# A change to a kernel

A Trainium2 kernel in raw Bass. Each change is traced through the code before it is run; then its result is given, and at the end why.

## The inputs

From the reference program:

~~~python
kernel_name = 'mk_conv_preact_d2_conv_nchw256_f6e5a5'
~~~

The reference program's inputs, by name, type and shape:

~~~text
x: float32 [1, 256, 96, 96]
L0_conv_Wq: float32 [256, 256]
L0_conv_bq: float32 [256]
L0_conv_Wk: float32 [256, 256]
L0_conv_bk: float32 [256]
L0_conv_Wv: float32 [256, 256]
L0_conv_bv: float32 [256]
L1_conv_Wc: float32 [256, 256]
L1_conv_bc: float32 [256]
L1_conv_Woff: float32 [4, 2, 256]
L1_conv_boff: float32 [4, 2]
L1_conv_Wwt: float32 [4, 256]
L1_conv_bwt: float32 [4]
~~~

## The kernel

This version passes the check below. Parts that the changes do not touch are left out, as marked.

~~~python
import itertools
from contextlib import ExitStack
import numpy as np
import concourse.bass as bass
from concourse import mybir
F32 = mybir.dt.float32
BF16 = mybir.dt.bfloat16
F32R = mybir.dt.float32r
U32 = mybir.dt.uint32
ALU = mybir.AluOpType
ACT = mybir.ActivationFunctionType
AX_X = mybir.AxisListType.X
ds = bass.ds
P = 128
C, H, W = 256, 96, 96
HW = H * W
CB = C // P
NT = HW // P
# ... lines 19 to 21 left out
HEADS = 4
NFLOW = 3 * HEADS
NPROJ = C + NFLOW
LEVELS = 255.0
ROUND = 1.5 * 2.0 ** 23
CHUNK = 512
NCH = HW // CHUNK
# ... lines 29 to 96 left out
def build(nc, x, WqT, bq, WvT, bv, WpT, bp, out):
# ... lines 98 to 100 left out
    out_c = out.rearrange("a (t p) h w -> p (a t) (h w)", p=P)
    table = nc.dram_tensor("table", (HW + W, 2 * C), F32, kind="Internal").ap()
    with ExitStack() as ctx:
        def sb(name, shape, dt=F32):
            return ctx.enter_context(nc.sbuf_tensor(name, shape, dt))
        def sem(name):
            return ctx.enter_context(nc.semaphore(name))
        ps = ctx.enter_context(nc.psum_tensor("ps", [P, 8, CHUNK], F32))
        xs = sb("xs", [P, CB, HW])
        ident = sb("ident", [P, P])
# ... lines 111 to 138 left out
        with ExitStack() as c0:
# ... lines 140 to 149 left out
            early = sb0("early", [P, 4 * C])
# ... lines 151 to 160 left out
            with ExitStack() as c1:
# ... lines 162 to 213 left out
                with nc.Block(no_gpsimd_drain=True) as block:
                    @block.sync
                    def _(sp):
                        for t in range(CB):
                            first = 0
                            for i, n in enumerate(PIECES[t]):
                                here = slice(first * CHUNK, (first + n) * CHUNK)
                                sp.dma_start(xs[:, t, here], x_c[t][:, here]).then_inc(x_landed[t][i], 16)
                                first += n
                            if t == 0:
                                sp.dma_start(group[:, :], k_["group"]).then_inc(c_landed, 16)
                                sp.dma_start(wv[:, :, :], WvT.rearrange("(t p) n -> p t n", p=P)).then_inc(w_landed, 16)
                                sp.dma_start(column("bvp"), bv).then_inc(w_landed, 16)
                        sp.dma_start(ana[:, :, :], k_["ana"].bitcast(BF16)).then_inc(ana_landed, 16)
                        sp.dma_start(identb[:, :], k_["identb"].bitcast(BF16)).then_inc(bq_landed, 16)
                        sp.dma_start(wq[:, :, :], WqT.rearrange("(t p) n -> p t n", p=P)).then_inc(bq_landed, 16)
                        sp.dma_start(wp[:, :, :], WpT.rearrange("(t p) n -> p t n", p=P)).then_inc(bq_landed, 16)
                        sp.dma_start(pick, k_["pick"].bitcast(BF16)).then_inc(bq_landed, 16)
                        for r in range(3):
                            sp.dma_start(bq3[r:r + 1, :], bq.rearrange("(a n) -> a n", a=1)).then_inc(bq_landed, 16)
                        sp.dma_start(column("eye3")[0:3, :], k_["ident"][0:3, 0:3]).then_inc(bq_landed, 16)
                        sp.dma_start(ident[:, :], k_["ident"]).then_inc(bq_landed, 16)
                        sp.dma_start(sel, k_["sel"]).then_inc(sel_landed, 16)
                        sp.wait_ge(bq_landed, 16 * 9)
                        sp.wait_ge(ana_landed, 16)
                    @block.vector
                    def _(dve):
# ... lines 241 to 246 left out
                        def chunk_stats(t):
                            j = 0
                            for i, n in enumerate(PIECES[t]):
                                dve.wait_ge(x_landed[t][i], 16)
                                for _ in range(n):
                                    V.bn_stats(stats[:, t, j, :], xs[:, t, j * CHUNK:(j + 1) * CHUNK]).then_inc(stats_done, 1)
# ... lines 253 to 373 left out
                    def _(act):
                        S = nc.scalar
# ... lines 376 to 414 left out
                        def two_steps(t, pair):
                            nxt = (t, pair + 1) if pair + 1 < half else (t + 1, 0)
                            for u in range(2):
                                act.wait_ge(abs_free, t * NQ + 2 * pair + u + CB * NQ + 1)
# ... lines 419 to 428 left out
                    def _(pe):
                        T = nc.tensor
# ... lines 431 to 479 left out
                        def v_quarter(n, chunk, i):
                            if i == 0:
                                pe.wait_ge(v_free, n + 2)
                            h, kb = i // 2, i % 2
# ... lines 484 to 514 left out
            with ExitStack() as c3:
                SLOTS = 3
                stage_all = sb0("stage", [P, SLOTS, 4 * C])
                stage = [[stage_all[:, i, h * 2 * C:(h + 1) * 2 * C].rearrange("p (a c) -> p a c", a=2) for h in range(2)]
                         for i in range(SLOTS)]
                stats = sb0("stats1", [P, CB, NCH, 6])
                ones_row = sb0("ones_row", [P, P])
                bias_row = sb0("bias_row", [P, NPROJ])
                grid = sb0("grid", [P, NT, NFLOW])
# ... lines 524 to 526 left out
                LAG = 4
# ... lines 528 to 546 left out
                parts_ready = sem("parts_ready")
# ... lines 548 to 566 left out
                stored = [sem(f"stored{i}") for i in range(SLOTS)]
# ... lines 568 to 570 left out
                LATE_V = EARLY_V + STEP_V
# ... lines 572 to 575 left out
                def sb3(name, shape, dt=F32):
                    return c3.enter_context(nc.sbuf_tensor(name, shape, dt))
                QUAD = 4 * C
                FLOWS = slice(C, C + 2 * HEADS)
                HEADS_COLS = slice(C, NPROJ)
                PAIRS = NT // 2
                BY_HEAD = ((3, 3, 2, 2), (3, 2, 2, 2), (3, 3, 3, 3), (3, 3, 3, 2))
                def kind(t):
                    return t % 2 + (2 if t >= NT - 2 else 0)
                ON_DVE = [[(k, q) for k in range(HEADS) for q in range(n[k])] for n in BY_HEAD]
                ON_PE = [[(k, q) for k in range(HEADS) for q in range(4) if (k, q) not in mine] for mine in ON_DVE]
                ND = [len(mine) for mine in ON_DVE]
                NP = [len(mine) for mine in ON_PE]
                HALF = 5
                TURNS = []
                for t in range(NT + 1):
                    rest = [(t - 1, n) for n in range(HALF, ND[kind(t - 1)])] if t > 0 else []
                    first = [(t, n) for n in range(HALF)] if t < NT else []
                    both = itertools.zip_longest(rest, first)
                    TURNS.append([a for two in both for a in two if a is not None])
                PLACE = {a: i for i, a in enumerate(itertools.chain(*TURNS))}
                SIZES = [1, 3, 8] + [12] * 5
                MOST = max(SIZES)
                FIRST = [sum(SIZES[:g]) for g in range(len(SIZES))]
                assert sum(SIZES) == NT
                GROUP_OF = [g for g, n in enumerate(SIZES) for _ in range(n)]
                UP_FRONT = 3
                FLOWS_AHEAD = 20
                weights = sb3("weights", [P, NT, HEADS, 4])
                wsum = sb3("wsum", [P, NT])
                index = sb3("index", [P, NT, HEADS], U32)
                wps = sb3("wps", [P, CB, NPROJ])
                mg_wide = sb3("mg_wide", [P, CB, P])
                first_x = late_first[:, :].rearrange("p (c n) -> p c n", c=CB)
                bias = sb3("bias", [P, C])
                pos = sb3("pos", [P, MOST, NFLOW])
                low = sb3("low", [P, MOST, 2 * HEADS])
                base = sb3("base", [P, MOST, 2 * HEADS])
                off = sb3("off", [P, MOST, 2 * HEADS])
                row = sb3("row", [P, MOST, HEADS])
                tent = sb3("tent", [P, 2, MOST, 2 * HEADS])
                top = sb3("top", [P, MOST])
                expo = sb3("expo", [P, MOST, HEADS])
                total = sb3("total", [P, MOST])
                share = sb3("share", [P, MOST])
# ... lines 621 to 650 stand in the diff
                sample = [pick_mask[:, 0:CB * 2 * P].rearrange("p (c n) -> p c n", c=CB), sb3("sample1", [P, CB, 2 * P])[:, :, :]]
                grid_landed = sem("grid_landed")
                mean1_in = sem("mean1_in")
                mean1_out = sem("mean1_out")
                var1_in = sem("var1_in")
# ... lines 656 to 664 left out
                flow_psum = sem("flow_psum")
                flow_taken = sem("flow_taken")
                off_ready = sem("off_ready")
                index_ready = sem("index_ready")
                dist_ready = sem("dist_ready")
                tent_ready = sem("tent_ready")
# ... lines 671 to 688 stand in the diff
                def flow_bank(g):
                    return (1, 4, 5)[g] if g < UP_FRONT else 7
                def added_by(t, n):
                    return PLACE[t, n] + 1
                def last_of_head(t, k):
# ... lines 694 to 699 stand in the diff
                        sp.wait_ge(parts_ready, 2)
                        sp.dma_start(bias_row[:, :], bp.rearrange("(a n) -> a n", a=1).broadcast_to([P, NPROJ])).then_inc(grid_landed, 16)
                        sp.dma_start(grid[:, :, :], k_["grid"]).then_inc(grid_landed, 16)
                        sp.wait_ge(zeros_ready, 1)
                        sp.dma_start(table[0:W, 0:C], zeros).then_inc(edges_stored, 16)
                        sp.dma_start(table[HW:HW + W, C:2 * C], zeros).then_inc(edges_stored, 16)
                        def store(n):
                            u = n % SLOTS
                            for h in range(2):
                                sp.wait_ge(stage_ready, 2 * n + h + 1)
                                r = chunk_of(n) * CHUNK + h * 2 * P
                                sp.dma_start(table[r + W:r + W + 2 * P, 0:C].rearrange("(a p) c -> p a c", p=P),
                                             stage[u][h]).then_inc(stored[u], 16)
                                sp.dma_start(table[r:r + 2 * P, C:2 * C].rearrange("(a p) c -> p a c", p=P),
                                             stage[u][h]).then_inc(stored[u], 16)
                        for n in range(NCH):
                            store(n)
# ... lines 717 to 729 stand in the diff
                        def biased_grid():
                            pool.wait_ge(grid_landed, 32)
                            nc.gpsimd.tensor_scalar(bias_row[:, FLOWS], bias_row[:, FLOWS], W / (W - 1.0), 0.0, ALU.mult, ALU.add) \
                                .then_inc(bias_row_ready, 1)
                            pool.wait_ge(bias_row_ready, 1)
                            nc.gpsimd.tensor_tensor(grid[:, :, :], grid[:, :, :],
                                                    bias_row[:, None, HEADS_COLS].broadcast_to([P, NT, NFLOW]), ALU.add) \
                                .then_inc(grid_ready, 1)
                        for n in range(NCH + LAG):
                            if n + 2 < NCH:
                                pool.wait_ge(parts_ready, 2 * n + 2)
                                synthesis(n + 2)
                            if n == 2:
                                biased_grid()
                            if n < LAG:
                                continue
                            pool.wait_ge(y_ready, n - LAG + 1)
                            here = columns(n - LAG)
# ... lines 748 to 770 stand in the diff
                    @block.vector
                    def _(dve):
                        V = nc.vector
                        V.tensor_copy(coef[:, :], ps[0:STACK, 6, 0:CB * P]).then_inc(coef_ready, 1)
                        dve.wait_ge(summed, 1)
                        both = ps[0:STACK, 4, :].rearrange("p (a n) -> p a n", a=2)
                        link(dve, V.tensor_copy(stack[:, :, :], both))
                        r = slice(2 * ROWS, STACK)
# ... lines 779 to 819 left out
                        def stat(n):
                            for cb in range(CB):
                                dve.wait_ge(x1_ready, 2 * n + cb + 1)
                                V.bn_stats(stats[:, cb, n, :], xs[:, cb, columns(n)]).then_inc(stats1_done, 1)
# ... lines 824 to 841 left out
                        for t in range(CB):
                            dve.wait_ge(x1_ready, 2 * (NCH - 1) + t + 1)
                            V.bn_stats(stats[:, t, NCH - 1, :], xs[:, t, columns(NCH - 1)]).then_inc(stats1_done, 1)
# ... lines 845 to 855 left out
                        for t in range(CB):
                            V.tensor_scalar(first_x[:, t, :], xs[:, t, 0:P], column("mg")[:, t:t + 1], None,
# ... lines 858 to 860 left out
                        V.tensor_tensor(wps[:, :, HEADS_COLS], wp[:, :, HEADS_COLS],
                                        column("rstd1")[:, :, None].broadcast_to([P, CB, NFLOW]), ALU.mult).then_inc(wps_ready, 1)
# ... lines 863 to 869 left out
                        def locate(g):
                            n, t0 = SIZES[g], FIRST[g]
                            r = slice(0, n)
                            dve.wait_ge(flow_psum, t0 + n)
                            both = ps[:, flow_bank(g), 0:n * NFLOW].rearrange("p (t f) -> p t f", f=NFLOW)
                            V.tensor_tensor(pos[:, r, :], both, grid[:, t0:t0 + n, :], ALU.add).then_inc(flow_taken, 1)
                            dve.wait_ge(flow_taken, g + 1)
                            at = pos[:, r, 0:2 * HEADS]
                            below = mark(V.tensor_scalar(low[:, r, :], at, -0.5, 0.0, ALU.add, ALU.max))
# ... lines 879 to 883 left out
                            V.tensor_scalar(index[:, t0:t0 + n, :], row[:, r, :], float(W), None, ALU.add).then_inc(index_ready, 1)
                            V.tensor_tensor(off[:, r, :], low[:, r, :], at, ALU.subtract).then_inc(off_ready, 1)
                        def soften(g):
                            n = SIZES[g]
                            r = slice(0, n)
                            logit = pos[:, r, 2 * HEADS:NFLOW]
                            link(dve, V.tensor_reduce(top[:, r], logit, AX_X, ALU.max))
                            V.tensor_tensor(expo[:, r, :], logit, top[:, r, None].broadcast_to([P, n, HEADS]), ALU.subtract) \
                                .then_inc(expo_in, 1)
                        def weigh(g):
                            n, t0 = SIZES[g], FIRST[g]
                            r = slice(0, n)
# ... lines 896 to 898 left out
                            link(dve, V.tensor_tensor(expo[:, r, :], expo[:, r, :], share[:, r, None].broadcast_to([P, n, HEADS]),
# ... lines 900 to 904 left out
                            for i in range(2):
                                for j in range(2):
                                    ins = V.tensor_tensor(weights[:, t0:t0 + n, :, 2 * i + j], pairs_of(tent[:, i, r, :], 0),
                                                          wy[:, j, r, :], ALU.mult)
                            link(dve, ins)
                            V.tensor_reduce(wsum[:, t0:t0 + n], weights[:, t0:t0 + n, :, :].rearrange("p t k q -> p t (k q)"),
                                            AX_X, ALU.add).then_inc(weights_ready, 1)
                        to_all = ps[:, 2, None, HEADS_COLS]
                        def shift(a, b):
                            return V.tensor_tensor(grid[:, a:b, :], to_all.broadcast_to([P, b - a, NFLOW]), grid[:, a:b, :], ALU.add)
                        up_front = FIRST[UP_FRONT]
# ... lines 916 to 922 left out
                        for t in range(CB):
                            V.tensor_scalar(wps[:, t, 0:C], wp[:, t, 0:C], column("rstd1")[:, t:t + 1], None,
# ... lines 925 to 928 left out
                        link(dve, shift(up_front, NT))
                        locate(2)
                        soften(2)
                        weigh(2)
                        def add(t, n):
                            p, i = t // 2, t % 2
# ... lines 935 to 948 stand in the diff
                                V.tensor_scalar(to, corner, weight, None, ALU.mult).then_inc(added, 1)
                            else:
                                dve.wait_ge(added, added_by(t, n - 1))
                                V.scalar_tensor_tensor(to, corner, weight, ps[:, DVE_SUM, i * C:(i + 1) * C],
# ... lines 953 to 959 stand in the diff
                        def result(p):
                            dve.wait_ge(projected, p + 1)
                            here = xs[:, :, p * 2 * P:(p + 1) * 2 * P]
                            V.tensor_tensor(here, ps[:, PROJECT[p % 2], :].rearrange("p (c n) -> p c n", c=CB), here,
                                            ALU.add).then_inc(out_ready, 1)
                        for p in range(PAIRS):
                            for g in range(UP_FRONT, len(SIZES)):
                                if max(FIRST[g] // 2 - 4, 0) == p:
# ... lines 968 to 973 left out
                            if p == LAST:
                                result(p - 3)
                            for g in range(UP_FRONT, len(SIZES)):
                                if FIRST[g] // 2 - 3 == p:
# ... lines 978 to 981 left out
                            if p == LAST:
                                result(p - 2)
                            elif p >= 3:
                                result(p - 3)
                        for a in TURNS[NT]:
                            add(*a)
                        join(NT - 1)
                        result(LAST - 1)
                        for i in range(2):
                            dve.wait_ge(projected, LAST + 1 + i)
                            here = xs[:, :, (NT - 2 + i) * P:(NT - 1 + i) * P]
                            V.tensor_tensor(here, ps[:, LAST_PROJECT[i], 0:2 * P].rearrange("p (c n) -> p c n", c=CB), here,
                                            ALU.add).then_inc(out_ready, 1)
                    @block.scalar
                    def _(act):
                        S = nc.scalar
                        def v_out(i):
                            chunk, bank = LATE_V[i]
                            act.wait_ge(late_v_psum, i + 1)
                            S.activation(v[:, 1, chunk * CHUNK:(chunk + 1) * CHUNK], ps[:, bank, :], ACT.Identity,
                                         bias=column("bvp")[:, 1:2]).then_inc(late_v_out, 1)
                        def square(n, cb):
                            act.wait_ge(parts_ready, 2 * n + cb + 1)
                            if n >= 1:
                                act.wait_ge(s2_ready, 2 * (n - 1) + cb + 1)
                            S.activation(sq_ring[cb][:, :], ps[:, 2 * cb, :], ACT.Square, scale=1.0 / HW)
                            S.activation(ps[:, 2 * cb + 1, :], ps[:, 2 * cb + 1, :], ACT.Square, scale=1.0 / HW) \
                                .then_inc(sq_ready, 1)
                        def root(n, cb):
                            act.wait_ge(s2_ready, 2 * n + cb + 1)
                            S.activation(s2_ring[n % 2][cb][:, :], s2_ring[n % 2][cb][:, :], ACT.Sqrt).then_inc(root_ready, 1)
                        def mask_out(r):
                            act.wait_ge(m_turned, r + 1)
                            S.copy(mask[0:SPLITS * BLOCKS, :], ps[0:SPLITS * BLOCKS, 5, 0:CHUNK // 2].bitcast(BF16)) \
                                .then_inc(mask_ready, 1)
                        def fill(n):
                            act.wait_ge(max_done, 2 * (n - 1) + 1)
                            S.copy(ps[:, 4, :], bias_q[:, :]).then_inc(bias_filled, 1)
                        def leave(n, h):
                            act.wait_ge(x1_turned, 2 * n + h + 1)
                            if h == 0 and n >= SLOTS:
                                act.wait_ge(stored[n % SLOTS], 64 * (n // SLOTS))
                            S.copy(stage[n % SLOTS][h].rearrange("p a c -> p (a c)"), ps[:, 6 + h, :]).then_inc(stage_ready, 1)
                        act.wait_ge(bias_psum, 1)
                        S.copy(bias_q[:, :], ps[:, 1, :]).then_inc(bias_kept, 1)
# ... lines 1027 to 1055 left out
                        S.activation(column("std"), ps[:, 3, 0:2], ACT.Sqrt, bias=column("eps")).then_inc(std1_out, 1)
                        def tents(g):
                            r = slice(0, SIZES[g])
# ... lines 1059 to 1061 left out
                            S.activation(tent[:, 0, r, :], off[:, r, :], ACT.Abs).then_inc(dist_ready, 1)
                            S.activation(tent[:, 1, r, :], off[:, r, :], ACT.Abs, bias=column("one")).then_inc(dist_ready, 1)
                            act.wait_ge(expo_in, g + 1)
                            S.activation(expo[:, r, :], expo[:, r, :], ACT.Exp).then_inc(expo_out, 1)
                            act.wait_ge(dist_ready, 2 * g + 2)
                            S.activation(tent[:, :, r, :], tent[:, :, r, :], ACT.Relu, scale=-1.0, bias=column("one")) \
                                .then_inc(tent_ready, 1)
                        def diags(t):
# ... lines 1070 to 1076 stand in the diff
                        def diag_sums(t):
                            if t >= DIAGS:
                                act.wait_ge(projected, (t - DIAGS) // 2 + 1)
                            S.activation(diag_sum[t % DIAGS], ident[:, :], ACT.Copy, scale=wsum[:, t:t + 1]).then_inc(sum_ready, 1)
                        def keep(p):
                            act.wait_ge(turned, p + 1)
# ... lines 1083 to 1093 stand in the diff
                            if p + 1 < PAIRS:
                                for t in range(2 * p + 2, 2 * p + 4):
                                    diags(t)
                            if p >= 1:
                                keep(p - 1)
                                for t in range(2 * p - 2, 2 * p):
                                    diag_sums(t)
                        for t in range(NT - 2, NT):
                            diag_sums(t)
                        for i in range(2):
                            act.wait_ge(turned, LAST + 1 + i)
                            if i == 0:
                                act.wait_ge(projected, LAST - 1)
                            S.copy(sample[LAST % 2][:, :, i * P:(i + 1) * P],
                                   ps[:, LAST_TURNED[i], 0:2 * P].rearrange("p (c n) -> p c n", c=CB)).then_inc(sample_ready, 1)
                    @block.tensor
                    def _(pe):
                        T = nc.tensor
                        def v_unit(i):
                            chunk, bank = LATE_V[i]
                            if i >= 2:
                                pe.wait_ge(late_v_out, i - 1)
                            for kb in range(CB):
                                m = T.matmul(ps[:, bank, :], wvs[:, kb, P:2 * P], xs[:, kb, chunk * CHUNK:(chunk + 1) * CHUNK],
                                             start=kb == 0, stop=kb == CB - 1)
                            m.then_inc(late_v_psum, 1)
                        def bias_rows(bank):
                            return T.matmul(ps[:, bank, :].rearrange("p (a c) -> p a c", a=2), ones[:, :],
                                            bqs[:, None, :].broadcast_to([P, 2, C]), start=True, stop=True)
                        def parts(n):
# ... lines 1124 to 1126 left out
                            for cb in range(CB):
                                if n >= 1:
                                    pe.wait_ge(s2_ready, 2 * (n - 1) + cb + 1)
                                for i in range(2):
                                    m = T.matmul(ps[:, 2 * cb + i, :], stack[:, i, cb * P:(cb + 1) * P], syn_ring[n % 2],
                                                 start=True, stop=True)
                                m.then_inc(parts_ready, 1)
                        def queries(n, h):
# ... lines 1135 to 1141 left out
                            for i in range(2 * h, 2 * h + 2):
                                o = ps[:, 4 + h, (i % 2) * C:(i % 2 + 1) * C]
                                for kb in range(CB):
                                    m = T.matmul(o, s2_ring[n % 2][kb][:, i * P:(i + 1) * P], wq[:, kb, :], start=False,
                                                 stop=kb == CB - 1, skip_group_check=True)
                            m.then_inc(q_ready, 1)
                        def mask_turn(r):
                            pe.wait_ge(m_ready, r + 1)
                            o = ps[0:SPLITS * BLOCKS, 5, 0:CHUNK // 2].bitcast(BF16)
                            for i in range(TPC):
                                m = T.transpose(o[:, i * P:(i + 1) * P], m_p[:, i, :, :].rearrange("p s b -> p (s b)"), identb[:, :])
                            m.then_inc(m_turned, 1)
                        def spread(n):
# ... lines 1155 to 1159 left out
                            elif n >= 2:
                                pe.wait_ge(stage_ready, 2 * (n - 2) + 2)
                            elif n == 1:
                                pe.wait_ge(y_ready, 1)
                            elif n == 0:
                                pe.wait_ge(late_v_out, len(LATE_V))
                            for cb in range(CB):
                                m = T.matmul(ps[:, spread_banks(n)[cb], :], pick[:, n % 3, cb * P:(cb + 1) * P], mask,
                                             start=True, stop=True)
                            m.then_inc(mask_psum, 1)
                        def turn(n):
# ... lines 1171 to 1173 left out
                            for h in range(2):
                                if n >= NCH - LAG - 1:
                                    pe.wait_ge(stage_ready, 2 * (n - 1) + h + 1)
                                for a in range(2):
                                    for cb in range(CB):
                                        at = chunk_of(n) * CHUNK + (2 * h + a) * P
                                        m = T.transpose(ps[:, 6 + h, a * C + cb * P:a * C + (cb + 1) * P],
                                                        xs[:, cb, at:at + P], ident[:, :])
# ... lines 1182 to 1185 left out
                        for i in range(2):
                            m = T.matmul(ps[0:STACK, 4, i * C:(i + 1) * C], sel[:, i, :], coef[:, :], start=True, stop=True)
# ... lines 1188 to 1193 left out
                        for n in range(NCH):
# ... lines 1195 to 1198 left out
                            elif n < len(STEP_V):
# ... lines 1200 to 1212 left out
                            spread(n)
                        for n in range(NCH - LAG, NCH):
                            turn(n)
                        pe.wait_ge(mean1_in, CB)
                        T.matmul(ps[:, 0, 0:2], group[:, :], column("mv").rearrange("p (t k) -> p k t", k=2)[:, 0, :],
# ... lines 1218 to 1223 stand in the diff
                            if i == 0 and g >= UP_FRONT:
                                if g == UP_FRONT:
# ... lines 1226 to 1235 stand in the diff
                                m = T.matmul(o, mg_wide[:, kb, :], wps[:, kb, cols], start=kb == 0, stop=kb == CB - 1 and not row)
                            if row:
                                m = T.matmul(o, ones_row[0:1, :], bias_row[0:1, cols], start=False, stop=True)
                            m.then_inc(bias_out, 1)
                        pe.wait_ge(first_ready, CB)
                        pe.wait_ge(wps_ready, 1)
                        for kb in range(CB):
                            m = T.matmul(ps[:, flow_bank(0), 0:NFLOW], first_x[:, kb, :], wps[:, kb, HEADS_COLS], start=kb == 0,
                                         stop=kb == CB - 1)
                        m.then_inc(flow_psum, 1)
                        pe.wait_ge(wide_ready, 1 + CB)
                        broadcast_bias(HEADS_COLS, 2, False)
                        pe.wait_ge(x1_ready, 2 * NCH)
                        for t in range(1, FLOWS_AHEAD):
                            flows(t)
                            if t == FIRST[1] + SIZES[1] - 1:
# ... lines 1252 to 1291 stand in the diff
                                pe.wait_ge(sample_ready, LAST - 1)
                            for cb in range(CB):
                                m = T.transpose(ps[:, LAST_TURNED[i], cb * P:(cb + 1) * P], sums[LAST % 2][:, i, cb * P:(cb + 1) * P],
                                                ident[:, :])
                            m.then_inc(turned, 1)
                        def last_project(i):
                            pe.wait_ge(sample_ready, LAST + 1 + i)
                            if i == 0:
                                pe.wait_ge(out_ready, LAST - 1)
                                pe.wait_ge(sum_ready, NT)
                            else:
                                pe.wait_ge(flow_taken, len(SIZES))
                            for cb in range(CB):
                                o = ps[:, LAST_PROJECT[i], cb * P:(cb + 1) * P]
                                for kb in range(CB):
                                    T.matmul(o, wps[:, kb, cb * P:(cb + 1) * P], sample[LAST % 2][:, kb, i * P:(i + 1) * P],
                                             start=kb == 0, stop=False)
                                m = T.matmul(o, bias[:, cb * P:(cb + 1) * P], diag_sum[(NT - 2 + i) % DIAGS], start=False, stop=True)
# ... lines 1310 to 1332 stand in the diff
def kernel(**inputs):
    import concourse.bacc as _bacc
    from concourse import mybir as _mybir
    from concourse.bass_utils import run_bass_kernel_spmd as _run
    g = {n: np.asarray(a) for n, a in inputs.items()}
    laid = {
        "x": g["x"],
        "WqT": g["L0_conv_Wq"].T, "bq": g["L0_conv_bq"],
        "WvT": g["L0_conv_Wv"].T, "bv": g["L0_conv_bv"].reshape(CB, P).T,
        "WpT": np.concatenate([g["L1_conv_Wc"], g["L1_conv_Woff"].reshape(2 * HEADS, C), g["L1_conv_Wwt"]]).T,
# ... lines 1343 to 1346 left out
    for name, a in laid.items():
        a = np.ascontiguousarray(a)
        arrays[f"in_{name}_dram"] = a
        args.append(nc.dram_tensor(f"in_{name}_dram", a.shape, _mybir.dt.from_np(a.dtype), kind="ExternalInput").ap())
    args.append(nc.dram_tensor("out_0_dram", (1, C, H, W), _mybir.dt.from_np(np.dtype("float32")),
                               kind="ExternalOutput").ap())
# ... lines 1353 to 1355 left out
~~~

## The check

Each version is built for the chip and then run in the instruction-level simulator with its race detector on. The run must end, and the outputs must be finite and agree with the reference within bounds. A version can fail by a data race, a semaphore race, a deadlock, NaN or inf, wrong values, a read of memory that it has not written, or a refusal by the build. The simulator fills memory that was never written with NaN and refuses most reads of bytes that still belong to an earlier tile. The race detector takes semaphore waits and drains, with what follows from them, as order. Queue order serves between TensorE's matmuls and transposes, except in the row-tile case below; on another engine it does not order a compute instruction's write after an earlier compute instruction's read, whatever the distance. It also counts as data races, when nothing orders them, two engines on one PSUM bank and 32-partition quadrant, reads included; two matmuls from different row tiles of one tiling mode into one bank and quadrant; and two Pool instructions in which different Q7 cores both read or both write the same 16 partitions, the cores being counted from each operand's start partition. A wait on an engine's compute instruction covers its earlier compute instructions. Most reads of SBUF or PSUM bytes last written under another tensor's name are refused, padding included.

## Change 1, to the kernel above

~~~diff
--- before.py
+++ after.py
@@ -621,30 +621,20 @@
                 wy = sb3("wy", [P, 2, MOST, HEADS])
                 DIAGS = 4
                 assert max(NP) < 8
-                MORE = 3
-                more = sb3("more", [P, MORE, QUAD])
                 v_flat = v[:, :, :].rearrange("p c n -> p (c n)")
                 places = [v_flat[:, i * QUAD:(i + 1) * QUAD] for i in range(CB * HW // QUAD)]
-                places += [stage_all[:, i, :] for i in range(SLOTS)] + [more[:, i, :] for i in range(MORE)] + [early[:, :]]
-                DONE_PAIRS = QUAD // (2 * P)
-                DONE_GROUPS = PAIRS // DONE_PAIRS
-                places += [xs[:, cb, i * QUAD:(i + 1) * QUAD] for i in range(DONE_GROUPS) for cb in range(CB)]
-                FIRST_DONE = len(places) - DONE_GROUPS * CB
-                JOINS = [2 * DONE_PAIRS * i + 22 for i in range(DONE_GROUPS)]
-                turn_of = list(range(DIAGS, FIRST_DONE))
-                uses = [0] * len(places)
-                held_by = [None] * len(places)
-                place_of, use_of, earlier = {}, {}, {}
-                for t in range(NT):
-                    if t in JOINS:
-                        i = FIRST_DONE + JOINS.index(t) * CB
-                        turn_of[0:0] = range(i, i + CB)
-                    for k in range(HEADS):
-                        a = turn_of.pop(0)
-                        turn_of.append(a)
-                        uses[a] += 1
-                        place_of[t, k], use_of[t, k], earlier[t, k] = a, uses[a], held_by[a]
-                        held_by[a] = (t, k)
+                places += [stage_all[:, i, :] for i in range(2)]
+                RING = 4
+                assert len(places) == DIAGS + RING * HEADS
+                def place_of(t, k):
+                    return DIAGS + t % RING * HEADS + k
+                def use_of(t):
+                    return t // RING + 1
+                ROLLED = (FIRST[5] - FLOWS_AHEAD) // 2
+                NO_FLOWS = (NT - FLOWS_AHEAD) // 2
+                assert (ROLLED - FIRST[4] // 2 + FLOWS_AHEAD // 2) % (MOST // 2) == 0 and ROLLED % 2 == 0 and NO_FLOWS % 2 == 0
+                ahead = [sb3(f"ahead{i}", [P, CB, 2 * P])[:, :, :] for i in range(2)]
+                ahead_ready = sem("ahead_ready")
                 diag = [[a[:, n * P:(n + 1) * P] for n in range(max(NP))] for a in places[:DIAGS]]
                 diag_sum = [a[:, 7 * P:8 * P] for a in places[:DIAGS]]
                 sums = [wq[:, :, :], wvs[:, :, :]]
@@ -671,18 +661,17 @@
                 expo_in = sem("expo_in")
                 expo_out = sem("expo_out")
                 weights_ready = sem("weights_ready")
-                landed = {i: sem(f"landed{i}") for i in range(len(places)) if uses[i]}
+                landed = {i: sem(f"landed{i}") for i in range(DIAGS, len(places))}
                 added = sem("added")
                 diag_ready = sem("diag_ready")
                 sum_ready = sem("sum_ready")
-                combined = sem("combined")
+                used = sem("used")
                 joined = sem("joined")
                 turned = sem("turned")
                 sample_ready = sem("sample_ready")
                 projected = sem("projected")
                 out_ready = sem("out_ready")
-                written = [sem(f"written{i}") for i in range(DONE_GROUPS)]
-                more_filled = sem("more_filled")
+                written = sem("written")
                 PE_SUM, DVE_SUM, TURNED, PROJECT = (0, 1), 2, (3, 4), (5, 6)
                 LAST = PAIRS - 1
                 LAST_TURNED, LAST_PROJECT = (TURNED[LAST % 2], PE_SUM[0]), (PROJECT[LAST % 2], 7)
@@ -694,6 +683,8 @@
                     return max(n for n, (head, _) in enumerate(ON_DVE[kind(t)]) if head == k)
                 def diags_by(t):
                     return sum(NP[kind(i)] for i in range(t + 1))
+                def used_by(t, k):
+                    return t * HEADS + k + 1
                 with nc.Block(no_gpsimd_drain=True) as block:
                     @block.sync
                     def _(sp):
@@ -717,13 +708,12 @@
                         for p in range(LAST):
                             sp.wait_ge(out_ready, p + 1)
                             sp.dma_start(out_c[:, :, p * 2 * P:(p + 1) * 2 * P], xs[:, :, p * 2 * P:(p + 1) * 2 * P]) \
-                                .then_inc(written[p // DONE_PAIRS], 16)
+                                .then_inc(written, 16)
                         for i in range(2):
                             sp.wait_ge(out_ready, LAST + 1 + i)
                             here = slice((NT - 2 + i) * P, (NT - 1 + i) * P)
-                            sp.dma_start(out_c[:, :, here], xs[:, :, here]).then_inc(written[LAST // DONE_PAIRS], 16)
-                        for i in range(DONE_GROUPS):
-                            sp.wait_ge(written[i], 16 * (DONE_PAIRS + (i == LAST // DONE_PAIRS)))
+                            sp.dma_start(out_c[:, :, here], xs[:, :, here]).then_inc(written, 16)
+                        sp.wait_ge(written, 16 * (PAIRS + 1))
                     @block.gpsimd
                     def _(pool):
                         nc.gpsimd.memset(zeros, 0.0).then_inc(zeros_ready, 1)
@@ -748,23 +738,17 @@
                             for cb in range(CB):
                                 nc.gpsimd.tensor_tensor(xs[:, cb, here], xs[:, cb, here], v[:, cb, here], ALU.add) \
                                     .then_inc(x1_ready, 1)
-                        nc.gpsimd.memset(more[:, :, :], 0.0).then_inc(more_filled, 1)
-                        pool.wait_ge(parts_ready, 2 * NCH)
-                        nc.gpsimd.memset(early[:, :], 0.0).then_inc(more_filled, 1)
                         for u in range(len(stored)):
                             pool.wait_ge(stored[u], 64 * (NCH // len(stored)))
                         pool.wait_ge(edges_stored, 32)
-                        pool.wait_ge(more_filled, 2)
                         for t in range(NT):
                             if t in FIRST:
                                 pool.wait_ge(index_ready, GROUP_OF[t] + 1)
                             for k in range(HEADS):
-                                a = place_of[t, k]
-                                if earlier[t, k]:
-                                    pool.wait_ge(added, added_by(earlier[t, k][0], last_of_head(*earlier[t, k])))
-                                    pool.wait_ge(combined, earlier[t, k][0] + 1)
-                                elif a >= FIRST_DONE:
-                                    pool.wait_ge(written[(a - FIRST_DONE) // CB], 16 * DONE_PAIRS)
+                                a = place_of(t, k)
+                                if t >= RING:
+                                    pool.wait_ge(added, added_by(t - RING, last_of_head(t - RING, k)))
+                                    pool.wait_ge(used, used_by(t - RING, k))
                                 nc.gpsimd.indirect_dma_start(places[a], None, table,
                                                              bass.IndirectOffsetOnAxis(ap=index[:, t, k:k + 1], axis=0)) \
                                     .then_inc(landed[a], 16)
@@ -935,14 +919,14 @@
                             mine = ON_DVE[kind(t)]
                             k, q = mine[n]
                             if n == 0 or mine[n - 1][0] != k:
-                                dve.wait_ge(landed[place_of[t, k]], 16 * use_of[t, k])
+                                dve.wait_ge(landed[place_of(t, k)], 16 * use_of(t))
                             if n == len(mine) - 1:
                                 if p >= 2:
                                     dve.wait_ge(turned, p - 1)
                                 to = sums[p % 2][:, i, :]
                             else:
                                 to = ps[:, DVE_SUM, i * C:(i + 1) * C]
-                            corner, weight = places[place_of[t, k]][:, q * C:(q + 1) * C], weights[:, t, k, q:q + 1]
+                            corner, weight = places[place_of(t, k)][:, q * C:(q + 1) * C], weights[:, t, k, q:q + 1]
                             if n == 0:
                                 if p >= 1:
                                     dve.wait_ge(added, added_by(t - 2, ND[kind(t - 2)] - 1))
@@ -953,7 +937,7 @@
                                                        ALU.mult, ALU.add).then_inc(added, 1)
                         def join(t):
                             p, i = t // 2, t % 2
-                            dve.wait_ge(combined, t + 1)
+                            dve.wait_ge(used, used_by(t, HEADS - 1))
                             dve.wait_ge(added, added_by(t, ND[kind(t)] - 1))
                             V.tensor_tensor(sums[p % 2][:, i, :], ps[:, PE_SUM[i], 0:C], sums[p % 2][:, i, :], ALU.add) \
                                 .then_inc(joined, 1)
@@ -1070,7 +1054,7 @@
                             if t in FIRST:
                                 act.wait_ge(weights_ready, GROUP_OF[t] + 1)
                             if t >= DIAGS:
-                                act.wait_ge(combined, t - DIAGS + 1)
+                                act.wait_ge(used, used_by(t - DIAGS, HEADS - 1))
                             for n, (k, q) in enumerate(ON_PE[kind(t)]):
                                 S.activation(diag[t % DIAGS][n], ident[:, :], ACT.Copy, scale=weights[:, t, k, q:q + 1]) \
                                     .then_inc(diag_ready, 1)
@@ -1083,11 +1067,18 @@
                             if p >= 2:
                                 act.wait_ge(projected, p - 1)
                             S.copy(sample[p % 2].rearrange("p c n -> p (c n)"), ps[:, TURNED[p % 2], :]).then_inc(sample_ready, 1)
+                        def fetch(p):
+                            if p - 2 >= ROLLED:
+                                act.wait_ge(flow_psum, 2 * (p - 1) + FLOWS_AHEAD)
+                            t = 2 * p + FLOWS_AHEAD
+                            S.copy(ahead[p % 2], xs[:, :, t * P:(t + 2) * P]).then_inc(ahead_ready, 1)
                         for g in range(UP_FRONT):
                             tents(g)
                             if g < 2:
                                 diags(g)
                         for p in range(PAIRS):
+                            if ROLLED <= p + 1 < NO_FLOWS:
+                                fetch(p + 1)
                             for g in range(UP_FRONT, len(SIZES)):
                                 if max(FIRST[g] // 2 - 4, 0) == p:
                                     tents(g)
@@ -1218,6 +1209,10 @@
                                  start=True, stop=True).then_inc(mean1_out, 1)
                         pe.wait_ge(var1_in, 1)
                         T.matmul(ps[:, 3, 0:2], group[:, :], column("e"), start=True, stop=True).then_inc(var1_out, 1)
+                        def flow_of(tile, bank, place):
+                            for kb in range(CB):
+                                m = T.matmul(ps[:, bank, place], tile[:, kb, :], wps[:, kb, C:NPROJ], start=kb == 0, stop=kb == CB - 1)
+                            m.then_inc(flow_psum, 1)
                         def flows(t):
                             g = GROUP_OF[t]
                             i = t - FIRST[g]
@@ -1226,10 +1221,7 @@
                                     pe.wait_ge(stage_ready, 2 * NCH)
                                 else:
                                     pe.wait_ge(flow_taken, g)
-                            for kb in range(CB):
-                                m = T.matmul(ps[:, flow_bank(g), i * NFLOW:(i + 1) * NFLOW], xs[:, kb, t * P:(t + 1) * P],
-                                             wps[:, kb, C:NPROJ], start=kb == 0, stop=kb == CB - 1)
-                            m.then_inc(flow_psum, 1)
+                            flow_of(xs[:, :, t * P:(t + 1) * P], flow_bank(g), slice(i * NFLOW, (i + 1) * NFLOW))
                         def broadcast_bias(cols, bank, row):
                             o = ps[:, bank, cols]
                             for kb in range(CB):
@@ -1252,40 +1244,45 @@
                                 pe.wait_ge(wps_ready, 1 + CB)
                                 pe.wait_ge(bias_row_ready, 1)
                                 broadcast_bias(slice(0, C), 3, True)
-                        def combine(t):
-                            i = t % 2
-                            pe.wait_ge(diag_ready, diags_by(t))
-                            if t >= 2:
-                                pe.wait_ge(joined, t - 1)
-                            mine = ON_PE[kind(t)]
+                        NP_PAIR = NP[0] + NP[1]
+                        def combine(at, u, i, mine, first=False):
+                            pe.wait_ge(diag_ready, at(NP_PAIR, len(mine) if i == 0 else NP_PAIR - NP[1] + len(mine)))
+                            if not first:
+                                pe.wait_ge(joined, at(2, i - 1))
                             for n, (k, q) in enumerate(mine):
+                                a = place_of(2 * u + i, k)
                                 if n == 0 or mine[n - 1][0] != k:
-                                    pe.wait_ge(landed[place_of[t, k]], 16 * use_of[t, k])
-                                m = T.matmul(ps[:, PE_SUM[i], 0:C], diag[t % DIAGS][n], places[place_of[t, k]][:, q * C:(q + 1) * C],
+                                    pe.wait_ge(landed[a], at(8, 16 - 8 * u))
+                                m = T.matmul(ps[:, PE_SUM[i], 0:C], diag[2 * u + i][n], places[a][:, q * C:(q + 1) * C],
                                              start=n == 0, stop=n == len(mine) - 1)
-                            m.then_inc(combined, 1)
-                        def transpose(p):
-                            pe.wait_ge(joined, 2 * p + 2)
-                            if p >= 2:
-                                pe.wait_ge(sample_ready, p - 1)
+                                if n == len(mine) - 1 or mine[n + 1][0] != k:
+                                    m.then_inc(used, 1)
+                        def transpose(at, u, full=True):
+                            pe.wait_ge(joined, at(2, 2))
+                            if full:
+                                pe.wait_ge(sample_ready, at(1, -1))
                             for i in range(2):
                                 for cb in range(CB):
                                     a = cb * 2 * P + i * P
-                                    m = T.transpose(ps[:, TURNED[p % 2], a:a + P], sums[p % 2][:, i, cb * P:(cb + 1) * P], ident[:, :])
+                                    m = T.transpose(ps[:, TURNED[u], a:a + P], sums[u][:, i, cb * P:(cb + 1) * P], ident[:, :])
                             m.then_inc(turned, 1)
-                        def project(p):
-                            pe.wait_ge(sample_ready, p + 1)
-                            if p >= 2:
-                                pe.wait_ge(out_ready, p - 1)
-                            pe.wait_ge(sum_ready, 2 * p + 2)
+                        def project(at, u, full=True):
+                            pe.wait_ge(sample_ready, at(1, 1))
+                            if full:
+                                pe.wait_ge(out_ready, at(1, -1))
+                            pe.wait_ge(sum_ready, at(2, 2))
                             for cb in range(CB):
-                                o = ps[:, PROJECT[p % 2], cb * 2 * P:(cb + 1) * 2 * P]
+                                o = ps[:, PROJECT[u], cb * 2 * P:(cb + 1) * 2 * P]
                                 for kb in range(CB):
-                                    T.matmul(o, wps[:, kb, cb * P:(cb + 1) * P], sample[p % 2][:, kb, :], start=kb == 0, stop=False)
+                                    T.matmul(o, wps[:, kb, cb * P:(cb + 1) * P], sample[u][:, kb, :], start=kb == 0, stop=False)
                                 for i in range(2):
                                     m = T.matmul(o[:, i * P:(i + 1) * P], bias[:, cb * P:(cb + 1) * P],
-                                                 diag_sum[(2 * p + i) % DIAGS], start=False, stop=i == 1)
+                                                 diag_sum[2 * u + i], start=False, stop=i == 1)
                             m.then_inc(projected, 1)
+                        def pair(p):
+                            return lambda a, b: a * p + b
+                        def back(at, n):
+                            return lambda a, b: at(a, b - a * n)
                         def last_transpose(i):
                             pe.wait_ge(joined, NT - 1 + i)
                             if i == 0:
@@ -1310,23 +1307,45 @@
                             m.then_inc(projected, 1)
                         pe.wait_ge(bias_ready, 1)
                         pe.wait_ge(wps_ready, 1 + CB)
-                        for p in range(LAST):
-                            combine(2 * p)
-                            if p >= 3:
-                                project(p - 3)
-                            combine(2 * p + 1)
-                            if p == LAST - 1:
-                                project(p - 2)
-                            for t in range(2 * p + FLOWS_AHEAD, min(2 * p + FLOWS_AHEAD + 2, NT)):
-                                flows(t)
-                            if p >= 1:
-                                transpose(p - 1)
-                        combine(NT - 2)
-                        project(LAST - 2)
-                        transpose(LAST - 1)
-                        combine(NT - 1)
+                        def one_pair(at, u, make_flows, p=None):
+                            early_on = p is not None and p < 5
+                            combine(at, u, 0, ON_PE[0], first=p == 0)
+                            if p is None or p >= 3:
+                                project(back(at, 3), 1 - u, full=not early_on)
+                            combine(at, u, 1, ON_PE[1], first=p == 0)
+                            make_flows()
+                            if p is None or p >= 1:
+                                transpose(back(at, 1), 1 - u, full=not (p is not None and p < 3))
+                        for p in range(ROLLED):
+                            t = 2 * p + FLOWS_AHEAD
+                            one_pair(pair(p), p % 2, lambda: [flows(t + i) for i in range(2)], p)
+                        with pe.Fori(0, (NO_FLOWS - ROLLED) // (MOST // 2)) as turn_of_group:
+                            with pe.Fori(0, MOST // 4) as two:
+                                for u in range(2):
+                                    def at(a, b):
+                                        return turn_of_group * (a * MOST // 2) + two * (2 * a) + (a * (ROLLED + u) + b)
+                                    def later_flows():
+                                        if u == 0:
+                                            pe.wait_ge(flow_taken, turn_of_group + 5)
+                                        pe.wait_ge(ahead_ready, at(1, 1 - ROLLED))
+                                        for i in range(2):
+                                            flow_of(ahead[u][:, :, i * P:(i + 1) * P], flow_bank(5),
+                                                    ds(two * (4 * NFLOW) + (2 * u + i) * NFLOW, NFLOW))
+                                    one_pair(at, u, later_flows)
+                        with pe.Fori(0, (LAST - 1 - NO_FLOWS) // 2) as two:
+                            for u in range(2):
+                                def at(a, b):
+                                    return two * (2 * a) + (a * (NO_FLOWS + u) + b)
+                                one_pair(at, u, lambda: None)
+                        now = pair(LAST - 1)
+                        one_pair(now, 0, lambda: project(back(now, 2), 0))
+                        now = pair(LAST)
+                        combine(now, 1, 0, ON_PE[2])
+                        project(back(now, 2), 1)
+                        transpose(back(now, 1), 0)
+                        combine(now, 1, 1, ON_PE[3])
                         last_transpose(0)
-                        project(LAST - 1)
+                        project(back(now, 1), 0)
                         last_project(0)
                         last_transpose(1)
                         last_project(1)
~~~

### Trace

1. Hunks in order.
 - Places: `more`, the `early` place and the xs places go. 18 v places plus 2 stage places remain, with `place_of`, `use_of`, `ROLLED`, `NO_FLOWS`, `ahead` and `ahead_ready`.
 - Semaphores: `combined` becomes `used`, the `written` list becomes one, `more_filled` goes, `landed` covers places 4 to 19.
 - `used_by` is new. Sync counts all stores on `written`.
 - Pool: memsets go; indirect loads wait on `added` and `used`.
 - Vector: `add` and `join` use the new names.
 - Scalar: `diags` waits on `used`; `fetch` copies xs into `ahead`.
 - Tensor: `flow_of`; `combine`, `transpose` and `project` take an affine `at` and a parity `u`; `pe.Fori` loops replace most of the unrolled loop.

2. Constants. HW = 9216, NT = 72, PAIRS = 36, LAST = 35, QUAD = 1024. v holds 18432 fp32 per partition, so 18 places, plus 2 is 20 = 4 + 4·4, and the assert holds. FIRST = 0, 1, 4, 12, 24, 36, 48, 60. ROLLED = (36−20)/2 = 8 and NO_FLOWS = 26. The second assert has (8−12+10) % 6 = 0 with 8 and 26 even. SBUF use falls: `more` was 12 KiB per partition, the two `ahead` tiles are 2 KiB each.

3. Ring reuse. Does Pool overwrite a place still read? At t = 4, head 0 takes place 4 again after `added_by(0, last_of_head(0, 0))` and `used_by(0, 0)` = 1. PE increments `used` where `n == len(mine) - 1 or mine[n + 1][0] != k`, once per head with a PE corner. No BY_HEAD entry is 4, so every head has one and each tile gives 4. The wait covers the reads by PE and by Vector.

4. First fill of the places. The stage places follow the `stored` waits (64·6 each). The v places were read by Pool's adds into xs, and `index_ready` follows `flow_psum`, behind PE's `pe.wait_ge(x1_ready, 2 * NCH)` for all but the first tile. For tile 0, PE waits `first_ready`, made from Vector work after the stats and their `x1_ready` waits for the last chunk. That closes the order of v against the loads.

5. `landed` in the loops. For pair p with u = p % 2, `at(8, 16 - 8 * u)` gives 8p + 16 − 8u. Pair 0: 16; pair 1: 16; pair 9: 80. `16 * use_of(t)` for t = 18 is 16·5 = 80. Agreed.

6. The first Fori. Its value is a(6g + 2·two + 8 + u) + b, with 3 × 3 × 2 trips, so pairs 8 to 25. The second covers 26 to 33 in 4 × 2 trips; 34 and 35 are written out. Every pair occurs once.

7. `fetch`. Act iteration p calls `fetch(p + 1)`, for pairs 8 to 25. PE waits `at(1, 1 - ROLLED)`: 1 at pair 8, 18 at pair 25. Is `ahead[0]` overwritten early? `fetch(10)` waits `flow_psum` 2·9 + 20 = 38, reached once pair 8 has made tiles 36 and 37. Its source xs is final by `x1_ready`, and the result that rewrites those columns comes ten pairs later, behind PE. Does it block? Iteration 9 waits for pair 8's flows, whose diags were written in iteration 7 and whose `flow_taken` 5 comes from locating group 4, whose last tile, 35, is made at pair 7. No cycle appears.

8. Flow columns. Pair 8 writes slots 0 and 1 of bank 7, pair 9 slots 2 and 3, pair 13 slots 10 and 11. Offset `two * 48 + (2u + i) * 12` agrees. `flow_taken` is waited at 5, 6, 7 for groups 5, 6, 7, the old `g`.

9. `joined`, `transpose`, `project`. `at(2, i - 1)` is t − 1, the old wait. `transpose(back(at, 1), 1 - u)` waits `sample_ready` for p − 2, the old value, and is reduced for pairs under 3. `project(back(at, 3))` skips `out_ready` for p < 5, where the old test was p − 3 ≥ 2. Pair 34 runs `project` of 31, then of 32, as before.

10. `diag_ready`. Old wait: `diags_by(t)`. The ND values are 3+3+2+2 = 10, 9, 12 and 11, so NP is 6, 7, 4, 5 and NP_PAIR = 13. New wait: `at(NP_PAIR, len(mine) if i == 0 else NP_PAIR - NP[1] + len(mine))`.
 - Pair 0: i = 0 gives 6; i = 1 gives 13 − 7 + 7 = 13. Agreed.
 - Pair 9: 117 + 6 = 123 and 130. Agreed.
 - Pair 35 passes `ON_PE[2]` and `ON_PE[3]`. i = 0 gives 455 + 4 = 459, and `diags_by(70)` = 455 + 4. Agreed.
 - Pair 35, i = 1: 455 + 13 − 7 + 5 = 466. The old value is `diags_by(71)` = 455 + 4 + 5 = 464.
 The offset 13 − 7 = 6 is tile 70's count only if tile 70 were of kind 0; it is of kind 2 and has 4.

11. Can `diag_ready` reach 466? Its printed increment is one per entry of `ON_PE[kind(t)]` in `diags`. Scalar calls `diags` for t = 0 and 1, then for 2p + 2 and 2p + 3 while p + 1 < 36, so up to 71, once each. The sum is 35·13 + 4 + 5 = 464. Nothing printed adds two more. PE stops at `combine(now, 1, 1, ON_PE[3])` for ever. With it `used` for tile 71 stays short, so Vector's `join(71)` stops, `out_ready` stays short, and Sync's last stores and `written` never complete.

12. Other places. Every printed operand stays in its proper memory: `ahead` is SBUF for the stationary operand, matmul output is PSUM, Scalar copies SBUF to SBUF. No bank gains an engine without the old `flow_taken`, `joined` or `sample_ready` waits.

13. Weighing. Up to pair 35 the orders close in steps 3 to 9. Whether the builder takes `wait_ge` on a Fori expression is not settled by any printed line. The count of step 10 is short by two on every schedule and leaves PE waiting, so a hang is forecast.

Verdict before the run: it deadlocks (chance of passing: 3 in 100).

### Result

The version deadlocked.

~~~text
DeadlockException: Deadlock detected!
simulate(): machine quiescent with 5 timeline(s) still parked — deadlock:
  The program has branches, so an instruction said to be still to come may never run.
  Core 0: PE is stuck at I-8522 (EventSemaphore, just before kernel.py:1256): diag_ready (Sem213) is 464 and must be >= 466. Everything found on this core that adds to it has run; ACT I-7040 (Activation, kernel.py:1059) is the last in program order.
  Core 0: ACT is stuck at I-7060 (EventSemaphore, just before kernel.py:1098): turned (Sem217) is 35 and must be >= 36. PE I-8534 (Matmult, kernel.py:1291) would add 1, but comes 8 instructions after I-8522, where PE is stuck; 1 more instruction would add to it.
  Core 0: SP is stuck at I-1561 (DMACopy, kernel.py:710): out_ready (Sem220) is 34 and must be >= 35. DVE I-5812 (TensorTensor, kernel.py:947) would add 1, but comes 2 instructions after I-5809, where DVE is stuck; 2 more instructions would add to it.
  Core 0: DVE is stuck at I-5809 (EventSemaphore, just before kernel.py:942): used (Sem215) is 284 and must be >= 288. PE I-8523 (Matmult, kernel.py:1256) would add 1, but comes 1 instruction after I-8522, where PE is stuck; 3 more instructions would add to it.
  Core 0: PL is stuck at I-8583 (EventSemaphore, just after kernel.py:752): barrier_Pool_Activation_PE_DVE_SP_gather (Sem96) is 0 and must be >= 4. ACT I-8575 (EventSemaphore, just after kernel.py:1098) would add 1, but comes 5 instructions after I-7060, where ACT is stuck; 3 more instructions would add to it.
~~~

## Trying a fix

Steps 10 and 11 found it: PE's stuck wait for diag_ready 466 is 455 + 6 + 5, while Scalar's total is 464 = 455 + 4 + 5. The repair must count tile 70 as NP[2] in the final combine only; the ACT, SP, DVE and PL lines follow from PE.

~~~diff
--- before.py
+++ after.py
@@ -1246,6 +1246,6 @@
                                 broadcast_bias(slice(0, C), 3, True)
                         NP_PAIR = NP[0] + NP[1]
-                        def combine(at, u, i, mine, first=False):
-                            pe.wait_ge(diag_ready, at(NP_PAIR, len(mine) if i == 0 else NP_PAIR - NP[1] + len(mine)))
+                        def combine(at, u, i, mine, first=False, before=NP[0]):
+                            pe.wait_ge(diag_ready, at(NP_PAIR, i * before + len(mine)))
                             if not first:
                                 pe.wait_ge(joined, at(2, i - 1))
@@ -1344,5 +1344,5 @@
                         project(back(now, 2), 1)
                         transpose(back(now, 1), 0)
-                        combine(now, 1, 1, ON_PE[3])
+                        combine(now, 1, 1, ON_PE[3], before=NP[2])
                         last_transpose(0)
                         project(back(now, 1), 0)
~~~

The last wait becomes 455 + 4 + 5 = 464, which Scalar reaches, and it still covers tile 71's five diagonals. All earlier waits keep their values, since NP_PAIR - NP[1] equals NP[0]. The run already passed both loops to pair 35. What remains is the tail, whose landed, joined, used and projected counts recount correctly, and a race that the deadlock may have kept from being reported. No space is added. Chance of passing: 88 in 100.

The patched version passed the check.

The pass confirms that 464 is reachable and that the tail after it ends, without a reported race; the patched version was not run on a chip. The patch cures the fault: `before=NP[2]` corrects one wait, the default NP[0] leaves the others at their values, and the loops stay. No other printed count shows the same slip.

## Why change 1 failed

The rule is the code's own arithmetic: a `wait_ge` above the sum of all increments is never met. Before the change `diags_by(t)` protected these lines, since it added `NP[kind(i)]` tile by tile and so followed the kinds of the last two. A chip would likely hang too (not run): the Trainium skill's page on debugging hangs lists unsatisfiable semaphore waits as a cause.

The trace in hindsight. The forecast was right. Steps 10 and 11 decided it, and both hold.

The first result settles step 13's doubt whether the builder takes `wait_ge` on a Fori expression: it built, and the simulator went through the loops to the last pair. The pass of the patched version further supports steps 5 to 9, since the outputs agreed and no race was reported. Step 4 leans partly on left-out Vector lines for the first tile.

To carry over. When unrolled semaphore targets are replaced by an affine count per pair, recompute the target for each specially shaped last tile, including what its partner tile contributes, and compare it with the total number of increments.
